# A change to a kernel

A Trainium2 kernel in raw Bass. Each change is traced through the code before it is run; then its result is given, and at the end why.

## The inputs

From the reference program:

~~~python
kernel_name = 'mk_decoder_preln_d1_seqx_r8_4970b2'
~~~

The reference program's inputs, by name, type and shape:

~~~text
x: float32 [4, 256, 256]
ctx_1024: float32 [4, 256, 128]
L0_attn_Wq: float32 [2048, 256]
L0_attn_Wk: float32 [512, 256]
L0_attn_Wv: float32 [512, 256]
L0_attn_Wo: float32 [256, 2048]
L0_xattn_in_proj_w: float32 [256, 128]
L0_xattn_conv_w: float32 [256, 4]
L0_xattn_conv_b: float32 [256]
L0_xattn_x_proj_w: float32 [40, 256]
L0_xattn_dt_proj_w: float32 [256, 8]
L0_xattn_dt_proj_b: float32 [256]
L0_xattn_A_log: float32 [256, 16]
L0_xattn_D: float32 [256]
L0_ffn_wq_gate: int32 [704, 256]
L0_ffn_s_gate: float32 [704]
L0_ffn_wq_up: int32 [704, 256]
L0_ffn_s_up: float32 [704]
L0_ffn_wq_down: int32 [256, 704]
L0_ffn_s_down: float32 [256]
~~~

## The kernel

This version passes the check below. Parts that the changes do not touch are left out, as marked.

~~~python
from contextlib import ExitStack
import numpy as np
import concourse.bass as bass
from concourse import mybir
F32 = mybir.dt.float32
BF16 = mybir.dt.bfloat16
F16 = mybir.dt.float16
I32 = mybir.dt.int32
ALU = mybir.AluOpType
ACT = mybir.ActivationFunctionType
AX = mybir.AxisListType
P = 128
B, S, HID = 4, 256, 256
H, KVH, HD = 32, 8, 64
GRP = H // KVH
TB = S // P
KT = HID // P
UNITS = B * KVH
GC = (GRP + 2) * HD
HALF = HD // 2
KG = P // HALF
GROUPS = UNITS // KG
NS = 16
DM = 128
DI = 256
EB = DI // P
DC = 4
DR = 8
XR = DR + 2 * NS
L = B * S
HF = 704
HT = -(-HF // P)
HP = [min(P, HF - P * i) for i in range(HT)]
EPS = 1e-5
ZERO_POINT = 128.0
MASKED = -3.0e38
TWICE = (10, 14, 18, 22, 25, 26)
SCANS = [0 if u < 5 or u == UNITS - 1 else 2 if u in TWICE else 1 for u in range(UNITS)]
LAST_PAIRS = {UNITS - 4: (0,), UNITS - 3: (1, 2), UNITS - 2: (3,)}
DOWN_AT = (12, 16, 19, 20, 23, 24)
NPAR = DC + 3 + NS
def fill_order():
    order = [("k", 0), ("q", 0), ("q", 1), ("v", 0), ("q", 2)]
    for u in range(UNITS):
        if u % KG == 1 and u // KG + 1 < GROUPS:
            order.append(("k", u // KG + 1))
        if u % KG == 2 and u // KG + 1 < GROUPS:
            order.append(("v", u // KG + 1))
        if u + 3 < UNITS:
            order.append(("q", u + 3))
    return order
FILLS = fill_order()
FILL_AT = {f: i for i, f in enumerate(FILLS)}
ROPES = [f for f in FILLS if f[0] != "v"]
ROPE_AT = {f: i for i, f in enumerate(ROPES)}
def fill_bank(f):
    return FILL_AT[f] % 2 if FILL_AT[f] < 4 else 0
def scans(u):
    at = sum(SCANS[:u])
    return range(at, at + SCANS[u])
def decoder_layer(nc, x, ctx_t, wqkv_t, wo_t, cos_t, sin_t, inproj_t, ssm_par, xproj_t, dtproj_t,
                  wgate_t, wup_t, wdown_t, s_gate, s_up, s_down, bc_scratch, out):
    ctx = ExitStack()
    with ctx:
        def sb(name, shape, dt=F32):
            return ctx.enter_context(nc.sbuf_tensor(name, shape, dt))
        def sem(name):
            return ctx.enter_context(nc.semaphore(name))
        LAST = B - 1
        wq = sb("wq", [P, KT, KVH, 2, P])
        wk = sb("wk", [P, KT, 2, 2, P])
        wv = sb("wv", [P, KT, KVH * HD])
        wo = sb("wo", [P, H // 2, HID])
        wgu_i = sb("wgu_i", [P, KT, HF], I32)
        wgu = sb("wgu", [P, 2, KT, HF], F16)
        wdn_i = sb("wdn_i", [P, HT, HID], I32)
        wdn = wdn_i[:].bitcast(F32)
        sgu = sb("sgu", [P, 2, HT])
        sdn = sb("sdn", [P, HID])
        cos_s = sb("cos_s", [P, 2, S])
        sin_s = sb("sin_s", [P, 2, S])
        xs = sb("xs", [P, B * TB, HID])
        x1 = sb("x1", [P, B * TB, HID])
        xt_all = sb("xt_all", [P, KT, L])
        stats = sb("stats", [P, B * TB, 6])
        mv = sb("mv", [P, B * TB, 2])
        rstd = sb("rstd", [P, B * TB])
        mv1 = sb("mv1", [P, B * TB, 2])
        rstd1 = sb("rstd1", [P, B * TB])
        nmr1 = sb("nmr1", [P, B * TB])
        mv2 = sb("mv2", [P, TB, 2])
        rstd2 = sb("rstd2", [P, TB])
        half = sb("half", [P, B * TB])
        eps = sb("eps", [P, TB])
        ident = sb("ident", [P, P])
        ident_b = sb("ident_b", [P, P], BF16)
        mask_diag = sb("mask_diag", [P, GRP * P], BF16)
        rc = sb("rc", [P, 2, 2, S])
        rs = sb("rs", [P, 2, S])
        qt = sb("qt", [P, 2, GRP // 2, S])
        kt = sb("kt", [P, 2, KG, S])
        vv = sb("vv", [P, 2, TB, KG * HD])
        nmax = sb("nmax", [P, 2, 2 * GRP])
        rsum = sb("rsum", [P, 2, 2 * GRP])
        rinv = sb("rinv", [P, 2, 2 * GRP])
        prob0 = sb("prob0", [P, 2, GRP, P])
        prob1 = sb("prob1", [P, 2, GRP, S])
        pt = sb("pt", [P, 3, 4 * P])
        rep_s = sb("rep_s", [P, 2, 4 * P])
        attn_t = sb("attn_t", [P, H // 2, S])
        par = sb("par", [P, EB, NPAR])
        a_neg = sb("a_neg", [P, EB, NS])
        a_exp = sb("a_exp", [P, EB, NS])
        inproj = sb("inproj", [P, DI])
        xproj = sb("xproj", [P, EB, XR])
        dtproj = sb("dtproj", [DR, DI])
        delta = sb("delta", [P, EB, L])
        du = sb("du", [P, EB, L])
        y = sb("y", [P, EB, L])
        decay = sb("decay", [P, 2, L])
        state = sb("state", [P, 2, L])
        bc = sb("bc", [P, 2, 2, L])
        ctxs = bc[:, 0, 0, :]
        u_s = bc[:, 1, :, :]
        xdbl = attn_t[:].rearrange("p a s -> p (a s)")[0:XR, 3 * L:4 * L]
        wide_first = wgu[:].rearrange("p w k n -> p (w k n)").bitcast(F32)[:, 0:2 * GRP * HD].rearrange(
            "p (c k) -> p c k", k=HD)
        wide_later = x1[:, LAST * TB:B * TB, :].rearrange("p t n -> p (t n)").rearrange("p (c k) -> p c k", k=HD)
        rwide = lambda u: wide_first if u < KVH else wide_later
        raw = prob0[:].rearrange("p a b s -> p (a b s)")
        cos_raw = raw[:, 0:TB * P].rearrange("p (t n) -> p t n", t=TB)
        sin_raw = raw[:, TB * P:2 * TB * P].rearrange("p (t n) -> p t n", t=TB)
        sz = kt[:, 0, 0:TB, :]
        gz = kt[:, 0, TB:2 * TB, :]
        xh2 = qt[:, 0, :, :]
        xh2_t = qt[:, 1, :, :].rearrange("p t n -> p (t n)").bitcast(F16).rearrange("p (c k n) -> p c k n", c=2, k=KT)
        gate = rc[:, 0, :, :]
        hid_t = prob1[:].rearrange("p a b s -> p (a b s)")[:, 0:HT * S].rearrange(
            "p (h s) -> p h s", h=HT)
        ps_so = ctx.enter_context(nc.psum_tensor("ps_so", [P, 4, 512], F32))
        ps_s, ps_o = ps_so[:, 0:3, :], ps_so[:, 3, :]
        ps_r = ctx.enter_context(nc.psum_tensor("ps_r", [P, 2, 512], F32))
        ps_p = ctx.enter_context(nc.psum_tensor("ps_p", [P, 2, 512], F32))
        ssm_in, tab_in, wo_in, ffn_in = (sem(n) for n in ("ssm_in", "tab_in", "wo_in", "ffn_in"))
        x_in = [sem("x_in0"), sem("x_in1")]
        wq_in = [sem(f"wq_in{g}") for g in range(KVH)]
        wk_in = [sem(f"wk_in{j}") for j in range(2)]
        wv_in = sem("wv_in")
        q_sp = [sem(f"q_sp{r}") for r in range(2)]
        q_pool = [sem(f"q_pool{r}") for r in range(2)]
        k_sp = [sem(f"k_sp{r}") for r in range(2)]
        k_pool = [sem(f"k_pool{r}") for r in range(2)]
        k_first = [sem("k_first_sp"), sem("k_first_pool")]
        k_in = [sem(f"k_in{r}") for r in range(2)]
        tab_ps, tab_sb = sem("tab_ps"), sem("tab_sb")
        up_in = sem("up_in")
        act_warm = sem("act_warm")
        ctx_in, par_in = sem("ctx_in"), sem("par_in")
        bc_out, bc_in0, bc_in1, out_done = (sem(n) for n in ("bc_out", "bc_in0", "bc_in1", "out_done"))
        bc_in = [bc_in0, bc_in1]
        consts = sem("consts")
        ln_stat, ln_rstd, ln_x = sem("ln_stat"), sem("ln_rstd"), sem("ln_x")
        xt_ps, xt_sb = sem("xt_ps"), sem("xt_sb")
        v_chain, p_chain = sem("v_chain"), sem("p_chain")
        inp_ps, tap_done, conv_done, u_done = sem("inp_ps"), sem("tap_done"), sem("conv_done"), sem("u_done")
        xdbl_ps, xdbl_sb, dt_ps, dt_v = sem("xdbl_ps"), sem("xdbl_sb"), sem("dt_ps"), sem("dt_v")
        sp_e, sp_w, sp_l, a_done = sem("sp_e"), sem("sp_w"), sem("sp_l"), sem("a_done")
        sp_c = sem("sp_c")
        ssm_ready = sem("ssm_ready")
        proj_done = sem("proj_done")
        score_done = sem("score_done")
        even_done = sem("even_done")
        pt_done = sem("pt_done")
        pv_done = sem("pv_done")
        wo_done = sem("wo_done")
        rope_mul = sem("rope_mul")
        v_copied = sem("v_copied")
        nmax_done = sem("nmax_done")
        rinv_done = sem("rinv_done")
        pt_copied = sem("pt_copied")
        exp_done = sem("exp_done")
        attn_copied = sem("attn_copied")
        rope_add = sem("rope_add")
        wide_done, rep_done, rep_copied = sem("wide_done"), sem("rep_done"), sem("rep_copied")
        decay_done = sem("decay_done")
        decay_free = sem("decay_free")
        drive_done = sem("drive_done")
        hc_done = sem("hc_done")
        y_sum = [sem(f"y_sum{e}") for e in range(EB)]
        x1_done = sem("x1_done")
        st1_done = sem("st1_done")
        r1_done = sem("r1_done")
        sz_done, gz_done = sem("sz_done"), sem("gz_done")
        gt_ps, x2_done, st2_done, r2_done = sem("gt_ps"), sem("x2_done"), sem("st2_done"), sem("r2_done")
        xh2_done, x2t_ps, x2t_sb = sem("xh2_done"), sem("x2t_ps"), sem("x2t_sb")
        bn2_done = sem("bn2_done")
        gu_ps, gate_done, hid_done = sem("gu_ps"), sem("gate_done"), sem("hid_done")
        dn_ps, res_done = sem("dn_ps"), sem("res_done")
        wq_done = sem("wq_done")
        x2lo_done = sem("x2lo_done")
        w_k = wqkv_t[:, :, GRP * HD:(GRP + 1) * HD].rearrange("(k p) (j g) (two i) -> k j two p g i", k=KT, j=2, two=2)
        w_q = wqkv_t[:, :, 0:GRP * HD].rearrange("(k p) g (h two i) -> k g two p h i", k=KT, two=2, i=HALF)
        def load_wq(queue, g):
            with nc.allow_non_contiguous_dma(reason="weights by the halves of a head, once"):
                for k in range(KT):
                    for c in range(2):
                        queue.dma_start(wq[:, k, g, c, :].rearrange("p (h i) -> p h i", i=HALF), w_q[k, g, c]
                                        ).then_inc(wq_in[g], 16)
        q_moves, k_moves = GRP, KG
        def move_q(queue, u, heads, landed):
            r = ROPE_AT["q", u]
            queue.wait_ge(rope_add, r + 1)
            if u >= 2:
                queue.wait_ge(score_done, 3 * (u - 1))
            for h in heads:
                for c in range(2):
                    to = (h % 2) * HD + c * HALF
                    queue.dma_start(qt[to:to + HALF, u % 2, h // 2, :], rc[h * HALF:(h + 1) * HALF, r % 2, c, :]
                                    ).then_inc(landed[u % 2], 16)
        def move_first_k(queue, c):
            queue.wait_ge(rope_add, 1)
            for to in (0, HD):
                queue.dma_start(kt[to + c * HALF:to + (c + 1) * HALF, 0, 0, :], rc[0:HALF, 0, c, :]
                                ).then_inc(k_first[c], 16)
        def k_sp_due(j):
            return 16 * (k_moves * (j // 2 + 1) - (2 if j % 2 == 0 else 0))
        def move_k(queue, j, heads, landed):
            r = ROPE_AT["k", j]
            queue.wait_ge(rope_add, r + 1)
            if j >= 2:
                queue.wait_ge(score_done, 3 * KG * (j - 1))
            for i in heads:
                for c in range(2):
                    queue.dma_start(kt[c * HALF:(c + 1) * HALF, j % 2, i, :],
                                    rc[i * HALF:(i + 1) * HALF, r % 2, c, :]).then_inc(landed[j % 2], 16)
        block = ctx.enter_context(nc.Block())
        @block.sync
        def _(sp):
            sp.dma_start(xs[:, 0:TB, :], x[0:S, :].rearrange("(t p) n -> p t n", p=P)).then_inc(x_in[0], 16)
            with nc.allow_non_contiguous_dma(reason="weights by the halves of a head, once"):
                def load_wk(j):
                    for k in range(KT):
                        for c in range(2):
                            sp.dma_start(wk[:, k, j, c, :].rearrange("p (g i) -> p g i", i=HALF), w_k[k, j, c]
                                         ).then_inc(wk_in[j], 16)
                load_wk(0)
                load_wq(sp, 0)
                load_wq(sp, 1)
                for k in range(KT):
                    sp.dma_start(wv[:, k, :].rearrange("p (g d) -> p g d", d=HD),
                                 wqkv_t[k * P:(k + 1) * P, :, (GRP + 1) * HD:GC]).then_inc(wv_in, 16)
                sp.dma_start(xproj[:], xproj_t.rearrange("(e p) n -> p e n", p=P)).then_inc(ssm_in, 16)
                sp.dma_start(dtproj[:], dtproj_t).then_inc(ssm_in, 16)
            def double_k(j):
                sp.wait_ge(k_sp[j % 2], k_sp_due(j))
                sp.wait_ge(k_pool[j % 2], 16 * k_moves * (j // 2 + 1))
                i = 0 if j else 1
                sp.dma_start(kt[HD:P, j % 2, i:, :], kt[0:HD, j % 2, i:, :]).then_inc(k_in[j % 2], 16)
            def load_bc(n):
                for c in range(2):
                    sp.dma_start(bc[:, n % 2, c, :], bc_scratch[c * NS + n:c * NS + n + 1, :].to_broadcast([P, L])
                                 ).then_inc(bc_in[n % 2], 16)
            full = P * (HT - 1)
            def load_ffn(u):
# ... lines 265 to 279 left out
                                     ).then_inc(ffn_in, 16)
                elif u == 13:
                    sp.wait_ge(wq_done, 1)
                    sp.dma_start(wgu_i[:], wup_t.rearrange("(k p) n -> p k n", p=P)).then_inc(up_in, 16)
            load_wq(sp, 2)
            move_first_k(sp, 0)
            move_q(sp, 0, range(GRP // 2), q_sp)
            move_k(sp, 0, range(1, KG // 2), k_sp)
            load_wq(sp, 4)
            double_k(0)
            move_q(sp, 1, range(GRP // 2), q_sp)
            with nc.allow_non_contiguous_dma(reason="weights by the halves of a head, once"):
                load_wk(1)
            for u in range(UNITS):
                if u + 2 < UNITS:
                    move_q(sp, u + 2, range(GRP // 2), q_sp)
                if u % KG == 2 and u // KG + 1 < GROUPS:
                    double_k(u // KG + 1)
                if u < 3:
                    load_wq(sp, 5 + u)
                if u == 1:
                    sp.wait_ge(xdbl_sb, 2)
                    sp.dma_start(bc_scratch, xdbl[DR:XR, :]).then_inc(bc_out, 16)
                if u == 2:
                    sp.wait_ge(bc_out, 16)
                    load_bc(0)
                if u == 2:
                    sp.dma_start(wo[:], wo_t.rearrange("(k p) n -> p k n", p=P)).then_inc(wo_in, 16)
                load_ffn(u)
                for v in scans(u - 1) if u else ():
                    if v % 2 == 1 and v // 2 + 2 < NS:
                        sp.wait_ge(hc_done, v + 1)
                        load_bc(v // 2 + 2)
                if u % KG == 1 and u // KG + 1 < GROUPS:
                    move_k(sp, u // KG + 1, range(KG // 2), k_sp)
                if u == 4:
                    sp.wait_ge(ssm_ready, 5)
                    load_bc(1)
            for b in range(B):
                sp.wait_ge(res_done, b + 1)
                sp.dma_start(out[b, :, :].rearrange("(t p) n -> p t n", p=P),
                             x1[:, b * TB:(b + 1) * TB, :]).then_inc(out_done, 16)
            sp.wait_ge(out_done, 16 * B)
        @block.gpsimd
        def _(pool):
            nc.gpsimd.memset(half[:], -0.5).then_inc(consts, 1)
            nc.gpsimd.memset(eps[:], EPS).then_inc(consts, 1)
            nc.gpsimd.memset(ident[:], 0.0).then_inc(consts, 1)
            nc.gpsimd.memset(ident_b[:], 0.0).then_inc(consts, 1)
            nc.gpsimd.memset(mask_diag[:], 0.0).then_inc(consts, 1)
            pool.wait_ge(consts, 5)
            for m in (ident, ident_b):
                nc.gpsimd.affine_select(out=m[:], in_=m[:], compare_op=ALU.not_equal, fill=1.0, base=0,
                                        pattern=[[-1, P]], channel_multiplier=1).then_inc(consts, 1)
            m0 = mask_diag[:].rearrange("p (h k) -> p h k", h=GRP)
            nc.gpsimd.affine_select(out=m0, in_=m0, compare_op=ALU.is_ge, fill=MASKED, base=0,
                                    pattern=[[0, GRP], [-1, P]], channel_multiplier=1).then_inc(consts, 1)
            def ln_rstds(lo, hi, step):
                r = rstd[:, lo * TB:hi * TB]
                pool.wait_ge(ln_stat, hi * TB)
                nc.gpsimd.tensor_scalar(r, mv[:, lo * TB:hi * TB, 1], EPS, 1.0, ALU.add, ALU.mult).then_inc(p_chain, 1)
                pool.wait_ge(p_chain, step)
                nc.gpsimd.tensor_tensor(r, r, half[:, lo * TB:hi * TB], ALU.pow).then_inc(ln_rstd, 1)
            ln_rstds(0, 1, 1)
            def add_rope(f):
                r = ROPE_AT[f]
                pool.wait_ge(rope_mul, 2 * (r + 1))
                nc.gpsimd.tensor_tensor(rc[:, r % 2, :, :], rc[:, r % 2, :, :], rs[:], ALU.add).then_inc(rope_add, 1)
            def add_y(v):
                pool.wait_ge(hc_done, v + 1)
                if v >= 2:
                    pool.wait_ge(y_sum[v % 2], 16 * (v // 2))
                nc.gpsimd.dma_start(y[:, v % 2, :], state[:, v % 2, :], accum_op=ALU.add).then_inc(y_sum[v % 2], 16)
            add_rope(("k", 0))
            move_first_k(nc.gpsimd, 1)
            add_rope(("q", 0))
            move_q(nc.gpsimd, 0, range(GRP // 2, GRP), q_pool)
            move_k(nc.gpsimd, 0, range(KG // 2, KG), k_pool)
            add_rope(("q", 1))
            move_q(nc.gpsimd, 1, range(GRP // 2, GRP), q_pool)
            ln_rstds(1, B, 2)
            def x1_rstd(lo, hi, step):
                r = rstd1[:, lo * TB:hi * TB]
                pool.wait_ge(st1_done, hi * TB)
                nc.gpsimd.tensor_scalar(r, mv1[:, lo * TB:hi * TB, 1], EPS, 1.0, ALU.add, ALU.mult
                                        ).then_inc(p_chain, 1)
                pool.wait_ge(p_chain, step)
                nc.gpsimd.tensor_tensor(r, r, half[:, lo * TB:hi * TB], ALU.pow).then_inc(r1_done, 1)
            for u in range(UNITS):
                for v in scans(u - 1)[:1] if u else ():
                    add_y(v)
                if u + 2 < UNITS:
                    add_rope(("q", u + 2))
                    move_q(nc.gpsimd, u + 2, range(GRP // 2, GRP), q_pool)
                for v in scans(u - 1)[1:] if u else ():
                    add_y(v)
                if u % KG == 1 and u // KG + 1 < GROUPS:
                    add_rope(("k", u // KG + 1))
                    move_k(nc.gpsimd, u // KG + 1, range(KG // 2, KG), k_pool)
                if u == UNITS - 3:
                    x1_rstd(0, LAST, 3)
            def ffn_rstd(b):
                pool.wait_ge(st2_done, b * TB + TB)
                nc.gpsimd.tensor_tensor(rstd2[:], mv2[:, :, 1], eps[:], ALU.add).then_inc(p_chain, 1)
                pool.wait_ge(p_chain, b + (4 if b < 2 else 5))
                nc.gpsimd.tensor_tensor(rstd2[:], rstd2[:], half[:, 0:TB], ALU.pow).then_inc(r2_done, 1)
            ffn_rstd(0)
            ffn_rstd(1)
            x1_rstd(LAST, B, 6)
            ffn_rstd(2)
            ffn_rstd(3)
        @block.scalar
        def _(act):
            def copy_v(j):
                act.wait_ge(proj_done, FILL_AT["v", j] + 1)
                if j >= 2:
                    act.wait_ge(pv_done, KG * (j - 1))
                nc.scalar.activation(vv[:, j % 2, :, :],
                                     ps_p[:, fill_bank(("v", j)), :].rearrange("p (t n) -> p t n", t=TB), ACT.Copy
                                     ).then_inc(v_copied, 1)
            def exps(u, part):
                act.wait_ge(nmax_done, u * 3 + 3 - part)
                r = u % 2
                for k in range(GRP if part == 0 else 2):
                    if part == 0:
                        o, i, c = prob0[:, r, k, :], ps_s[:, 0, k * P:(k + 1) * P], k
                        head = k - GRP
                    else:
                        c = GRP + 2 * (part - 1) + k
                        head = 2 * k + part - 1
                        o, i = prob1[:, r, c - GRP, :], ps_s[:, part, k * S:(k + 1) * S]
                    nc.scalar.activation(o, i, ACT.Exp, bias=nmax[:, r, c:c + 1],
                                         accum_out=rsum[:, r, GRP + head:GRP + head + 1]).then_inc(exp_done, 1)
            def copy_pt(u, fill):
                act.wait_ge(pt_done, u * 3 + fill + 1)
                nc.scalar.activation(pt[:, fill, :], ps_r[:, fill % 2, :], ACT.Copy).then_inc(pt_copied, 1)
            def widen(u):
                act.wait_ge(rinv_done, u + 1)
                if u >= 1:
                    act.wait_ge(rep_done, u)
                nc.scalar.activation(rwide(u), rinv[:, u % 2, :].rearrange("p (c k) -> p c k", k=1).to_broadcast(
                    [P, 2 * GRP, HD]), ACT.Copy).then_inc(wide_done, 1)
            def copy_rep(u):
                act.wait_ge(rep_done, u + 1)
                if u >= 2:
                    act.wait_ge(attn_copied, u - 1)
                nc.scalar.activation(rep_s[:, u % 2, :], ps_r[:, 1, :], ACT.Copy).then_inc(rep_copied, 1)
            def decays(v):
                if v == 0:
                    act.wait_ge(ssm_ready, 5)
                    act.wait_ge(bc_out, 16)
                act.wait_ge(decay_free, v + 1)
                nc.scalar.activation(
                    decay[:, v % 2, :].rearrange("p (b s) -> p b s", b=B)[:, :, 1:],
                    delta[:, v % 2, :].rearrange("p (b s) -> p b s", b=B)[:, :, 1:],
                    ACT.Exp, scale=a_neg[:, v % 2, v // 2:v // 2 + 1]).then_inc(decay_done, 1)
            nc.scalar.dma_start(inproj[:], inproj_t).then_inc(ctx_in, 16)
            nc.scalar.dma_start(ctxs, ctx_t).then_inc(ctx_in, 16)
            nc.scalar.dma_start(cos_raw, cos_t[:, 0:P].rearrange("(t p) n -> p t n", p=P)).then_inc(tab_in, 16)
            with nc.allow_non_contiguous_dma(reason="the sines of the upper halves, once"):
                pick = sin_t[:, 0:2 * P].rearrange("(t p) (h two i) -> t two p h i", p=P, two=2, i=HALF)
                for t in range(TB):
                    nc.scalar.dma_start(sin_raw[:, t, :].rearrange("p (h i) -> p h i", i=HALF), pick[t, 1]
                                        ).then_inc(tab_in, 16)
            nc.scalar.dma_start(par[:], ssm_par.rearrange("(e p) n -> p e n", p=P)).then_inc(par_in, 16)
# ... lines 445 to 447 left out
            def first_tap(e):
                act.wait_ge(par_in, 16)
                act.wait_ge(inp_ps, 2 * e + 2)
                nc.scalar.activation(du[:, e, :].rearrange("p (h n) -> p h n", h=2), ps_so[:, 2 * e:2 * e + 2, :],
                                     ACT.Identity, bias=par[:, e, DC:DC + 1], scale=par[:, e, DC - 1:DC]
                                     ).then_inc(tap_done, 1)
            def copy_xt(b):
                act.wait_ge(xt_ps, b + 1)
                src = ps_r[:, 0, :] if b == 0 else ps_p[:, 1, :]
                nc.scalar.activation(xt_all[:, :, b * S:(b + 1) * S], src.rearrange("p (k s) -> p k s", k=KT), ACT.Copy
                                     ).then_inc(xt_sb, 1)
            def silu_u(e):
                act.wait_ge(conv_done, (DC - 1) * (e + 1))
                nc.scalar.activation(u_s[:, e, :], du[:, e, :], ACT.Silu).then_inc(u_done, 1)
            copy_xt(0)
            first_tap(0)
# ... lines 464 to 481 left out
            def prepare_scan(u):
                if u < EB:
                    e = u
                    act.wait_ge(dt_v, 2 * (e + 1))
                    nc.scalar.activation(decay[:, e, :], delta[:, e, :], ACT.Abs).then_inc(sp_e, 1)
                    act.wait_ge(sp_e, 2 * e + 1)
                    nc.scalar.activation(decay[:, e, :], decay[:, e, :], ACT.Exp, scale=-1.0).then_inc(sp_e, 1)
                if u == EB:
                    for e in range(EB):
                        act.wait_ge(sp_w, e + 1)
                        nc.scalar.activation(y[:, e, :], state[:, e, :], ACT.Ln).then_inc(sp_l, 1)
            def unit(u):
                nxt = u + 1 < UNITS
                copy_pt(u, 0)
                copy_pt(u, 1)
                for v in scans(u)[:1]:
                    decays(v)
                if nxt:
# ... lines 500 to 507 left out
                if nxt:
                    widen(u + 1)
                for v in scans(u)[1:]:
                    decays(v)
                if 1 <= u < B:
# ... lines 513 to 518 left out
            def silu_z(b):
                if b:
                    act.wait_ge(gz_done, b)
                for t in range(TB):
                    i = b * TB + t
                    nc.scalar.activation(sz[:, t, :], x1[:, i, :], ACT.Silu, bias=nmr1[:, i:i + 1],
                                         scale=rstd1[:, i:i + 1]).then_inc(sz_done, 1)
            def copy_x2t(b):
                act.wait_ge(x2t_ps, b + 1)
                nc.scalar.activation(xh2_t[:, 0, :, :], ps_r[:, 1, :].rearrange("p (k s) -> p k s", k=KT),
                                     ACT.Copy).then_inc(x2t_sb, 1)
            def gates(b):
                for i in range(HT):
                    act.wait_ge(gu_ps, b * HT + i + 1)
                    if b or i >= 2:
                        act.wait_ge(hid_done, b * HT + i - 1)
                    m = HP[i]
                    nc.scalar.activation(gate[0:m, i % 2, :], ps_s[0:m, i % 3, 0:S], ACT.Silu,
                                         scale=sgu[0:m, 0, i:i + 1]).then_inc(gate_done, 1)
            def ffn(b):
                if b + 2 < B:
                    if b + 2 == LAST:
                        act.wait_ge(r1_done, 4)
                    silu_z(b + 2)
                gates(b)
                if b < LAST:
                    copy_x2t(b + 1)
# ... lines 546 to 553 left out
        def _(dve):
            chain = [0]
            def then(ins):
                chain[0] += 1
                ins.then_inc(v_chain, 1)
                dve.wait_ge(v_chain, chain[0])
            dve.sem_inc(x1_done, 1)
            def ln_stats(lo, hi):
                for i in range(lo * TB, hi * TB):
                    nc.vector.bn_stats(stats[:, i, :], xs[:, i, :]).then_inc(v_chain, 1)
                chain[0] += (hi - lo) * TB
                dve.wait_ge(v_chain, chain[0])
                for i in range(lo * TB, hi * TB):
                    nc.vector.bn_aggr(mv[:, i, :], stats[:, i, :]).then_inc(ln_stat, 1)
            def ln_apply(lo, hi, step):
                dve.wait_ge(ln_rstd, step)
                dve.wait_ge(ln_stat, hi * TB)
                for i in range(lo * TB, hi * TB):
                    nc.vector.tensor_scalar(x1[:, i, :], xs[:, i, :], mv[:, i, 0:1], rstd[:, i:i + 1],
                                            ALU.subtract, ALU.mult).then_inc(ln_x, 1)
            dve.wait_ge(x_in[0], 16)
            ln_stats(0, 1)
            ln_apply(0, 1, 1)
            def rope(f):
                r, ps = ROPE_AT[f], ps_p[:, fill_bank(f), :].rearrange("p (c s) -> p c s", c=2)
                dve.wait_ge(proj_done, FILL_AT[f] + 1)
                if r >= 2:
                    kind, i = ROPES[r - 2]
                    if kind == "q":
                        dve.wait_ge(q_sp[i % 2], 16 * q_moves * (i // 2 + 1))
                        dve.wait_ge(q_pool[i % 2], 16 * q_moves * (i // 2 + 1))
                    else:
                        if i == 0:
                            dve.wait_ge(k_first[0], 16 * 2)
                            dve.wait_ge(k_first[1], 16 * 2)
                        dve.wait_ge(k_sp[i % 2], k_sp_due(i))
                        dve.wait_ge(k_pool[i % 2], 16 * k_moves * (i // 2 + 1))
                if r >= 1:
                    dve.wait_ge(rope_add, r)
                if f[0] == "q":
                    nc.vector.tensor_tensor(rc[:, r % 2, :, :], ps, cos_s[:], ALU.mult).then_inc(rope_mul, 1)
                    nc.vector.tensor_tensor(rs[:], ps[:, ::-1, :], sin_s[:], ALU.mult).then_inc(rope_mul, 1)
                else:
                    nc.vector.scalar_tensor_tensor(rc[:, r % 2, :, :], ps, HD ** 0.5, cos_s[:], ALU.mult, ALU.mult
                                                   ).then_inc(rope_mul, 1)
                    nc.vector.scalar_tensor_tensor(rs[:], ps[:, ::-1, :], HD ** 0.5, sin_s[:], ALU.mult, ALU.mult
                                                   ).then_inc(rope_mul, 1)
            def negmax(u):
                for part in (2, 1, 0):
                    dve.wait_ge(score_done, u * 3 + 3 - part)
                    k, c = (GRP, 0) if part == 0 else (2, GRP + 2 * (part - 1))
                    nc.vector.tensor_reduce(nmax[:, u % 2, c:c + k],
                                            ps_s[:, part, :].rearrange("p (k s) -> p k s", k=k),
                                            AX.X, ALU.max, negate=True).then_inc(nmax_done, 1)
            def reciprocals(u):
                dve.wait_ge(exp_done, u * 8 + 8)
                if u >= 2:
                    dve.wait_ge(wide_done, u - 1)
                nc.vector.reciprocal(rinv[:, u % 2, :], rsum[:, u % 2, :]).then_inc(rinv_done, 1)
            def convolve(e, lags):
                dve.wait_ge(tap_done, e + 1)
                dve.wait_ge(inp_ps, 2 * e + 2)
                acc = du[:, e, :].rearrange("p (b s) -> p b s", b=B)
                src = ps_so[:, 2 * e:2 * e + 2, :].rearrange("p h (b s) -> p (h b) s", b=B // 2)
                for lag in lags:
                    if lag > 1:
                        dve.wait_ge(conv_done, (DC - 1) * e + lag - 1)
                    nc.vector.scalar_tensor_tensor(acc[:, :, lag:], src[:, :, 0:S - lag],
                                                   par[:, e, DC - 1 - lag:DC - lag], acc[:, :, lag:],
                                                   ALU.mult, ALU.add).then_inc(conv_done, 1)
            def add_dt(i):
                e, h = divmod(i, 2)
                dve.wait_ge(dt_ps, i + 1)
                nc.vector.tensor_scalar(delta[:, e, h * 512:(h + 1) * 512], ps_p[:, 1, :],
                                        par[:, e, DC + 1:DC + 2], None, ALU.add).then_inc(dt_v, 1)
            dve.wait_ge(par_in, 16)
            convolve(0, (1,))
            dve.wait_ge(tab_sb, 4)
            rope(("k", 0))
            rope(("q", 0))
            convolve(0, range(2, DC))
            convolve(1, range(1, DC))
            rope(("q", 1))
            negmax(0)
            dve.wait_ge(x_in[1], 16)
            ln_stats(1, B)
            ln_apply(1, B, 2)
            reciprocals(0)
            def prepare_scan(g):
                if g == 1:
                    dve.wait_ge(a_done, 1)
                    nc.vector.tensor_scalar(a_neg[:], a_exp[:], -1.0, None, ALU.mult).then_inc(ssm_ready, 1)
                if g in (1, 2):
                    e = g - 1
                    dve.wait_ge(sp_e, 2 * (e + 1))
                    nc.vector.tensor_scalar(state[:, e, :], decay[:, e, :], 1.0, None, ALU.add).then_inc(sp_w, 1)
                    dve.wait_ge(sp_w, e + 1)
                    nc.vector.scalar_tensor_tensor(decay[:, e, :], state[:, e, :], 1.0, decay[:, e, :],
                                                   ALU.subtract, ALU.subtract).then_inc(sp_c, 1)
                if g >= 3:
                    e = g - 3
                    dve.wait_ge(sp_c, e + 1)
                    dve.wait_ge(sp_l, e + 1)
                    then(nc.vector.tensor_tensor(y[:, e, :], y[:, e, :], decay[:, e, :], ALU.subtract))
                    then(nc.vector.scalar_tensor_tensor(delta[:, e, :], delta[:, e, :], 0.0, y[:, e, :],
                                                        ALU.max, ALU.add))
                    dve.wait_ge(u_done, e + 1)
                    nc.vector.tensor_tensor(du[:, e, :], delta[:, e, :], u_s[:, e, :], ALU.mult
                                            ).then_inc(ssm_ready, 1)
                    nc.vector.tensor_scalar(y[:, e, :], u_s[:, e, :], par[:, e, DC + 2:DC + 3], None, ALU.mult
                                            ).then_inc(ssm_ready, 1)
                    nc.vector.memset(decay[:, e, :].rearrange("p (b s) -> p b s", b=B)[:, :, 0:1], 0.0
                                     ).then_inc(decay_free, 1)
            def drive(v):
                n = v // 2
                dve.wait_ge(bc_in[n % 2], (n // 2 + 1) * 32)
                if v >= 2:
                    dve.wait_ge(y_sum[v % 2], 16 * (v // 2))
                nc.vector.tensor_tensor(state[:, v % 2, :], du[:, v % 2, :], bc[:, n % 2, 0, :], ALU.mult
                                        ).then_inc(drive_done, 1)
            def scan(v):
                dve.wait_ge(drive_done, v + 1)
                dve.wait_ge(decay_done, v + 1)
                nc.vector.tensor_tensor_scan(state[:, v % 2, :], decay[:, v % 2, :], state[:, v % 2, :], 0.0,
                                             ALU.mult, ALU.add).then_inc(decay_free, 1)
            def times_c(v):
                dve.wait_ge(decay_free, v + 3)
                nc.vector.tensor_tensor(state[:, v % 2, :], state[:, v % 2, :], bc[:, (v // 2) % 2, 1, :], ALU.mult
                                        ).then_inc(hc_done, 1)
            def scale_attn(u):
                b, g = divmod(u, KVH)
                dve.wait_ge(pv_done, u + 1)
                dve.wait_ge(rep_copied, u + 1)
                if b:
                    dve.wait_ge(wo_done, u - KVH + 1)
                nc.vector.tensor_tensor(attn_t[:, 2 * g:2 * g + 2, :], ps_o[:].rearrange("p (k s) -> p k s", k=2),
                                        rep_s[:, u % 2, :].rearrange("p (k s) -> p k s", k=2), ALU.mult
                                        ).then_inc(attn_copied, 1)
            def add_attention(b):
                dve.wait_ge(wo_done, KVH * (b + 1))
                nc.vector.tensor_tensor(x1[:, b * TB:(b + 1) * TB, :], ps_p[:, 1, :].rearrange("p (t n) -> p t n", t=TB),
                                        xs[:, b * TB:(b + 1) * TB, :], ALU.add).then_inc(x1_done, 1)
            def dequantise_gate():
                dve.wait_ge(ffn_in, 16 * 8)
                nc.vector.tensor_scalar(wgu[:, 0, :, :], wgu_i[:], ZERO_POINT, None, ALU.subtract
                                        ).then_inc(wq_done, 1)
            def dequantise_up():
                dve.wait_ge(up_in, 16)
                nc.vector.tensor_scalar(wgu[:, 1, :, :], wgu_i[:], ZERO_POINT, None, ALU.subtract
                                        ).then_inc(wq_done, 1)
            def dequantise_down(i):
                m = HP[i]
                dve.wait_ge(ffn_in, 16 * 8)
                nc.vector.scalar_tensor_tensor(wdn[0:m, i, :], wdn_i[0:m, i, :], ZERO_POINT,
                                               sdn[0:m, :], ALU.subtract, ALU.mult).then_inc(wq_done, 1)
            def x1_stats(lo, hi):
                dve.wait_ge(x1_done, 1 + hi)
                for i in range(lo * TB, hi * TB):
                    nc.vector.bn_stats(stats[:, i, :], x1[:, i, :]).then_inc(v_chain, 1)
                chain[0] += (hi - lo) * TB
                dve.wait_ge(v_chain, chain[0])
                for i in range(lo * TB, hi * TB):
                    nc.vector.bn_aggr(mv1[:, i, :], stats[:, i, :]).then_inc(st1_done, 1)
            def x1_nmr(lo, hi, step):
                dve.wait_ge(r1_done, step)
                nc.vector.scalar_tensor_tensor(nmr1[:, lo * TB:hi * TB], mv1[:, lo * TB:hi * TB, 0], -1.0,
                                               rstd1[:, lo * TB:hi * TB], ALU.mult, ALU.mult
                                               ).then_inc(r1_done, 1)
            def unit(u):
                todo = scans(u)
                if u + 2 < UNITS:
                    rope(("q", u + 2))
                if u == 0:
                    add_dt(0)
                if u == 1:
                    add_dt(3)
                if u:
                    scale_attn(u - 1)
                if u + 1 < UNITS:
                    negmax(u + 1)
                if u == 0:
                    add_dt(1)
                    add_dt(2)
                if u in (2 * KVH, 3 * KVH):
                    add_attention(u // KVH - 2)
                if u == UNITS - KVH // 2:
                    add_attention(LAST - 1)
                if 1 <= u < 5:
                    prepare_scan(u)
                for v in todo[:1]:
                    drive(v)
                    scan(v)
                if u % KG == 1 and u // KG + 1 < GROUPS:
                    rope(("k", u // KG + 1))
                if u + 1 < UNITS:
                    reciprocals(u + 1)
                for v in todo[:1]:
                    times_c(v)
                for v in todo[1:]:
                    drive(v)
                    scan(v)
                    times_c(v)
                if u == 11:
                    dequantise_gate()
                if u == 15:
                    dequantise_up()
                if u in DOWN_AT:
                    dequantise_down(DOWN_AT.index(u))
                if u == UNITS - 5:
                    x1_stats(0, LAST - 1)
                if u == UNITS - 4:
                    x1_stats(LAST - 1, LAST)
                if u == UNITS - 2:
                    x1_nmr(0, LAST, 1)
            def gate_z(b):
                dve.wait_ge(sz_done, b * TB + TB)
                if b:
                    dve.wait_ge(gt_ps, b)
                nc.vector.tensor_tensor(gz, y[:, :, b * S:(b + 1) * S], sz, ALU.mult).then_inc(gz_done, 1)
            def sum_x2(b):
                dve.wait_ge(gt_ps, b + 1)
                nc.vector.tensor_tensor(xs[:, b * TB:(b + 1) * TB, :],
                                        ps_r[:, 0, :].rearrange("p (t n) -> p t n", t=TB),
                                        x1[:, b * TB:(b + 1) * TB, :], ALU.add).then_inc(x2_done, 1)
                dve.wait_ge(x1_done, 2)
                dve.wait_ge(x2_done, b + 1)
                for t in range(TB):
                    nc.vector.bn_stats(stats[:, t, :], xs[:, b * TB + t, :]).then_inc(bn2_done, 1)
                dve.wait_ge(x1_done, 2)
                dve.wait_ge(bn2_done, b * TB + TB)
                for t in range(TB):
                    nc.vector.bn_aggr(mv2[:, t, :], stats[:, t, :]).then_inc(st2_done, 1)
            def norm_x2(b):
                dve.wait_ge(r2_done, b + 1)
                dve.wait_ge(st2_done, b * TB + TB)
                for t in range(TB):
                    nc.vector.tensor_scalar(xh2[:, t, :], xs[:, b * TB + t, :], mv2[:, t, 0:1],
                                            rstd2[:, t:t + 1], ALU.subtract, ALU.mult).then_inc(xh2_done, 1)
            def split_x2(b):
                dve.wait_ge(x2t_sb, b + 1)
                nc.vector.tensor_tensor(xh2_t[:, 1, :, :], ps_r[:, 1, :].rearrange("p (k s) -> p k s", k=KT),
                                        xh2_t[:, 0, :, :], ALU.subtract).then_inc(x2lo_done, 1)
            def hidden(b, i):
                m = HP[i]
                dve.wait_ge(gate_done, b * HT + i + 1)
                if i == 0 and b:
                    dve.wait_ge(dn_ps, b * TB)
                nc.vector.scalar_tensor_tensor(hid_t[0:m, i, :], ps_s[0:m, i % 3, S:2 * S],
                                               sgu[0:m, 1, i:i + 1], gate[0:m, i % 2, :],
                                               ALU.mult, ALU.mult).then_inc(hid_done, 1)
            def result(b):
                dve.wait_ge(dn_ps, b * TB + TB)
                nc.vector.tensor_tensor(x1[:, b * TB:(b + 1) * TB, :], ps_p[:, :, 0:HID],
                                        xs[:, b * TB:(b + 1) * TB, :], ALU.add).then_inc(res_done, 1)
            def ffn(b):
                for i in range(HT):
                    hidden(b, i)
                    if i == 0 and b < LAST:
                        norm_x2(b + 1)
                    if i == 2 and b == 0:
                        x1_stats(LAST, B)
                    if i == 3 and b + 2 < B:
                        gate_z(b + 2)
                if b < LAST:
# ... lines 818 to 826 left out
            for e in range(EB):
                dve.wait_ge(y_sum[e], 16 * NS)
            gate_z(0)
            sum_x2(0)
# ... lines 831 to 841 left out
            def transpose_x(b):
                o = ps_r[:, 0, :] if b == 0 else ps_p[:, 1, :]
                pe.wait_ge(ln_x, TB * (b + 1))
                if b == 1:
                    pe.wait_ge(dt_v, 2 * EB)
                elif b:
                    pe.wait_ge(xt_sb, b)
                for k in range(KT):
                    for t in range(TB):
                        last = nc.tensor.transpose(o[:, k * S + t * P:k * S + (t + 1) * P],
                                                   x1[:, b * TB + t, k * P:(k + 1) * P], ident[:])
                last.then_inc(xt_ps, 1)
            def project_ctx(e, halves):
                pe.wait_ge(ctx_in, 32)
                for h in halves:
                    nc.tensor.matmul(ps_so[:, 2 * e + h, :], inproj[:, e * P:(e + 1) * P],
                                     ctxs[:, h * 512:(h + 1) * 512], start=True, stop=True).then_inc(inp_ps, 1)
            def project_dt(i):
                e, h = divmod(i, 2)
                pe.wait_ge(xdbl_sb, 2)
                if i:
                    pe.wait_ge(dt_v, i)
                nc.tensor.matmul(ps_p[:, 1, :], dtproj[:, e * P:(e + 1) * P], xdbl[0:DR, h * 512:(h + 1) * 512],
                                 start=True, stop=True).then_inc(dt_ps, 1)
# ... lines 866 to 905 left out
                def dot(bank, col, h, t, keys, start=False):
                    lo = (h % 2) * HD
                    return nc.tensor.matmul(ps_s[:, bank, col:col + keys],
                                            qt[lo:lo + HD, r, h // 2, t * P:(t + 1) * P],
                                            kt[lo:lo + HD, j % 2, u % KG, 0:keys], start=start, stop=False)
                def mask(bank):
                    if bank == 0:
                        o, m = ps_s[:, 0, :], mask_diag[:]
                    else:
                        o = ps_s[:, bank, :].rearrange("p (h t k) -> p h t k", h=2, t=TB)[:, :, 1, :]
                        m = mask_diag[:, 0:2 * P].rearrange("p (h k) -> p h k", h=2)
                    nc.tensor.matmul(o, ident_b[:], m, start=False, stop=True).then_inc(score_done, 1)
# ... lines 918 to 953 left out
            def replicate(u):
                pe.wait_ge(wide_done, u + 1)
                pe.wait_ge(pt_copied, u * 3 + 2)
                for pair in range(GRP // 2):
                    for t in range(TB):
                        c = t * GRP + 2 * pair
                        src = rwide(u)[:, c:c + 2, :].rearrange("p o k -> p (o k)")
                        last = nc.tensor.transpose(ps_r[:, 1, pair * S + t * P:pair * S + (t + 1) * P],
                                                   src, ident[:])
                last.then_inc(rep_done, 1)
# ... lines 964 to 1051 left out
            def transpose_gz(b):
                pe.wait_ge(gz_done, b + 1)
                if b == 0:
                    pe.wait_ge(pt_copied, 3 * UNITS)
                else:
                    pe.wait_ge(x2_done, b)
                for lt in range(TB):
                    for et in range(EB):
                        last = nc.tensor.transpose(ps_r[:, 0, lt * HID + et * P:lt * HID + (et + 1) * P],
                                                   gz[:, et, lt * P:(lt + 1) * P], ident[:])
                last.then_inc(gt_ps, 1)
            def transpose_x2(b):
                pe.wait_ge(xh2_done, b * TB + TB)
                if b:
                    pe.wait_ge(x2lo_done, b)
                else:
                    pe.wait_ge(rep_copied, UNITS)
                for k in range(KT):
                    for t in range(TB):
                        last = nc.tensor.transpose(ps_r[:, 1, k * S + t * P:k * S + (t + 1) * P],
                                                   xh2[:, t, k * P:(k + 1) * P], ident[:])
                last.then_inc(x2t_ps, 1)
# ... lines 1074 to 1101 left out
            def ffn(b):
                gate_up(b, range(0, 4))
                if b < LAST:
                    transpose_x2(b + 1)
                gate_up(b, range(4, HT))
                if b + 2 < B:
                    transpose_gz(b + 2)
                down(b)
# ... lines 1110 to 1125 left out
def kernel(x, ctx_1024, L0_attn_Wq, L0_attn_Wk, L0_attn_Wv, L0_attn_Wo, L0_xattn_in_proj_w, L0_xattn_conv_w,
# ... lines 1127 to 1135 left out
    cos_t = (np.tile(cos, (1, 2 * (GRP + 1))) * scale).astype(np.float32)
    sin_t = (np.tile(np.concatenate([-sin, sin], 1), (1, GRP + 1)) * scale).astype(np.float32)
# ... lines 1138 to 1160 left out
    args = [nc.dram_tensor(k, v.shape, mybir.dt.from_np(v.dtype), kind="ExternalInput").ap()
            for k, v in arrays.items()]
    bc_scratch = nc.dram_tensor("bc_scratch", (2 * NS, L), F32, kind="Internal").ap()
    out = nc.dram_tensor("out", (B, S, HID), F32, kind="ExternalOutput").ap()
# ... lines 1165 to 1168 left out
~~~

## The check

Each version is built for the chip and then run in the instruction-level simulator with its race detector on. The run must end, and the outputs must be finite and agree with the reference within bounds. A version can fail by a data race, a semaphore race, a deadlock, NaN or inf, wrong values, a read of memory that it has not written, or a refusal by the build. The simulator fills memory that was never written with NaN and refuses most reads of bytes that still belong to an earlier tile. The race detector takes semaphore waits and drains, with what follows from them, as order. Queue order serves between TensorE's matmuls and transposes, except in the row-tile case below; on another engine it does not order a compute instruction's write after an earlier compute instruction's read, whatever the distance. It also counts as data races, when nothing orders them, two engines on one PSUM bank and 32-partition quadrant, reads included; two matmuls from different row tiles of one tiling mode into one bank and quadrant; and two Pool instructions in which different Q7 cores both read or both write the same 16 partitions, the cores being counted from each operand's start partition. A wait on an engine's compute instruction covers its earlier compute instructions. Most reads of SBUF or PSUM bytes last written under another tensor's name are refused, padding included.

## Change 1, to the kernel above

~~~diff
--- before.py
+++ after.py
@@ -350,6 +350,15 @@
                 if v >= 2:
                     pool.wait_ge(y_sum[v % 2], 16 * (v // 2))
                 nc.gpsimd.dma_start(y[:, v % 2, :], state[:, v % 2, :], accum_op=ALU.add).then_inc(y_sum[v % 2], 16)
+            def drive(v):
+                n = v // 2
+                pool.wait_ge(ssm_ready, 5)
+                pool.wait_ge(bc_in[n % 2], (n // 2 + 1) * 32)
+                if v >= 2:
+                    pool.wait_ge(y_sum[v % 2], 16 * (v // 2))
+                    pool.wait_ge(hc_done, v - 1)
+                nc.gpsimd.tensor_tensor(state[:, v % 2, :], du[:, v % 2, :], bc[:, n % 2, 0, :], ALU.mult
+                                        ).then_inc(drive_done, 1)
             add_rope(("k", 0))
             move_first_k(nc.gpsimd, 1)
             add_rope(("q", 0))
@@ -368,6 +377,8 @@
             for u in range(UNITS):
                 for v in scans(u - 1)[:1] if u else ():
                     add_y(v)
+                for v in scans(u)[:1]:
+                    drive(v)
                 if u + 2 < UNITS:
                     add_rope(("q", u + 2))
                     move_q(nc.gpsimd, u + 2, range(GRP // 2, GRP), q_pool)
@@ -667,8 +678,7 @@
             def drive(v):
                 n = v // 2
                 dve.wait_ge(bc_in[n % 2], (n // 2 + 1) * 32)
-                if v >= 2:
-                    dve.wait_ge(y_sum[v % 2], 16 * (v // 2))
+                dve.wait_ge(y_sum[v % 2], 16 * (v // 2))
                 nc.vector.tensor_tensor(state[:, v % 2, :], du[:, v % 2, :], bc[:, n % 2, 0, :], ALU.mult
                                         ).then_inc(drive_done, 1)
             def scan(v):
@@ -741,7 +751,6 @@
                 if 1 <= u < 5:
                     prepare_scan(u)
                 for v in todo[:1]:
-                    drive(v)
                     scan(v)
                 if u % KG == 1 and u // KG + 1 < GROUPS:
                     rope(("k", u // KG + 1))
~~~

### Trace

1. The hunks.
 - Hunk 1 adds a Pool `drive(v)`. It reads `du`, `bc[:, n % 2, 0, :]`, writes `state[:, v % 2, :]`, waits on `ssm_ready`, `bc_in`, `y_sum`, `hc_done`, and increments `drive_done`.
 - Hunk 2 calls it in Pool's unit loop for `scans(u)[:1]`, after the first `add_y`, before `add_rope`.
 - Hunk 3 makes the vector `drive` wait on `y_sum` unconditionally.
 - Hunk 4 drops `drive(v)` from the vector loop over `todo[:1]`; the loop over `todo[1:]` keeps its own.

2. Numbering. `SCANS` is 0 for units 0-4, so units 5-9 hold v=0..4. Unit 10 holds 5,6; unit 11 holds 7; 12 holds 8; 13 holds 9; 14 holds 10,11. Further on, 25 holds 24,25, 26 holds 26,27, and unit 30 holds 31. Pool now drives every first scan; the vector engine drives 6, 11, 16, 21, 25, 27.

3. Is the Pool operation legal and initialised? All operands are SBUF F32 on 128 partitions from partition 0, so each Q7 core keeps its own 16; no PSUM is involved. `du` is written in `prepare_scan` with `ssm_ready` increments. One increment comes at g=1 and two each at g=3 and 4, total 5, and `pool.wait_ge(ssm_ready, 5)` takes them all. The old `state` readers (ScalarE `Ln`, the `sp_c` instruction) were waited for by `sp_l` and `sp_c` before those increments. `bc` arrives by two DMAs of 16, matching `(n // 2 + 1) * 32`. This closes.

4. Does the new Pool blocking make a cycle? At u=5 Pool stops for `ssm_ready` 5, produced in vector unit 4. That unit needs `rope(("q", 6))`, whose earlier Pool additions and moves precede Pool's u=5, and `negmax(5)`, whose q was moved at Pool u=3. SP's `load_bc(1)` at u=4 needs the same `ssm_ready`. At u=27, drive(28) needs `load_bc(14)`, issued in SP u=26 after `hc_done` 26 and after q 28, which Pool u=26 adds. At u=26, drive(26) waits for add_y(24), issued just above it. The printed lines show no cycle; the unseen parts of `load_ffn`, `scores` and `unit` are not guessed.

5. Is the overwrite of `state` ordered? For v=7, `y_sum[1]` must reach 48, covering add_y of 1, 3, 5, and `hc_done` must reach 6, covering times_c(5). The buffer is free. A later `load_bc` waits for `hc_done` of the odd scan, which follows the scan and hence, if `drive_done` means what it says, Pool's `bc` read.

6. Hunk 3: for v=6, the first vector drive left, the bound is 48, from add_y of 0, 2, 4, all issued by Pool u=10. No v below 2 reaches this function, so dropping the condition changes no executed wait.

7. Can `drive_done` be met by the wrong engine? `scan(v)` waits `dve.wait_ge(drive_done, v + 1)`. With single scans, drive(1) on Pool stands behind add_y(0), which waits `hc_done` 1, after scan(0). So increments 1 through 6 are fixed in order: drive(5) follows add_y(4).

8. Unit 10 on the vector engine: scan(5), then times_c(5) giving `hc_done`=6, then drive(6), then scan(6) waiting `drive_done` >= 7. Pool u=11 meanwhile: add_y(5) waits `hc_done` 6, then drive(7) waits `bc_in[1]` at 64 (n=3), `y_sum[1]` at 48 and `hc_done` at 6. n=3 was loaded after `hc_done` 4. Does any of these follow drive(6)? The DMA of add_y(5) needs only times_c(5), which is before drive(6). add_y(6), which would order it, is issued by Pool only after drive(7) and `move_q`. Nothing orders them.

9. Thus with six earlier increments, the seventh can come from drive(6) on the vector engine or drive(7) on Pool. If Pool's comes first, scan(6) starts with drive(6) not known complete; the Trainium skill warns that queue order on the vector engine does not make a read-after-write safe. In time the DMA usually delays drive(7), so values would probably be right, but the detector judges by order. The same pattern recurs at units 14/15, 18/19, 22/23, 25/26 and 26/27.

10. Weighing: operands, buffer reuse and progress close on the printed lines. The ambiguous wait at scan(6) exists on every schedule because no wait orders drive(7) after drive(6). A data race on `state` is only its consequence. The forecast is a semaphore race on `drive_done`.

Verdict before the run: it fails with a semaphore race (chance of passing: 5 in 100).

### Result

The version failed with a semaphore race.

~~~text
SemaphoreRace: Pool (I-630) increments semaphore 180:drive_done from 7 to 8 and is not ordered after DVE (I-2342)'s wait for it >= 7, which can be met by DVE (I-2340) (incremented it to 7) and also by this update: on hardware the wait may pass after either.
~~~

## Trying a fix

Steps 8 and 9 found it. Pool's I-630 is `drive(7)`, raising `drive_done` from 7 to 8; DVE's I-2342 is `scan(6)`'s wait for 7, and I-2340 is `drive(6)`. The repair tried here puts each Pool increment after all `v` earlier ones, at every engine handover.

~~~diff
--- before.py
+++ after.py
@@ -354,4 +354,5 @@
                 n = v // 2
                 pool.wait_ge(ssm_ready, 5)
+                pool.wait_ge(drive_done, v)
                 pool.wait_ge(bc_in[n % 2], (n // 2 + 1) * 32)
                 if v >= 2:
~~~

Pool's `drive(7)` now follows the increment to 7, so `scan(6)` can count only `drive(6)`; the other handovers get the same order. The new risk is a deadlock. `drive(6)` needs `add_y(4)`, issued in Pool's unit 10, and `drive(27)` needs `add_y(25)`, issued in unit 26, both before the new wait. The next `add_rope` needs a later vector unit anyway. A hidden second race is the remaining doubt. Chance of passing: 90 in 100.

The patched version passed the check.

The run confirms that the race on `drive_done` is gone and that no deadlock or second race follows; the patched version was not run on a chip. The patch cures the fault. It gives up any overlap of a Pool drive with the vector drive just before it, at six handovers. Placing Pool's `drive(v)` after the second `add_y` loop should also serve, since `add_y(6)` waits for `hc_done` 7; that was not run.

## Why change 1 failed

The check names a semaphore race as a failure. An increment that a wait for at least a count did not count, and by which that wait can also be met in place of one it counted, must be ordered after that wait, or after the increments it counted. Before the change every drive was on the vector engine, each issued after the previous scan's wait.

Chip harm is not run: whether Pool's drive, behind a DMA, could finish before the vector engine's is not settled.

The trace in hindsight. The forecast was right. Step 8 decided it: it went through the waits of Pool's drive and found none that follows the vector drive; `ssm_ready` 5, which it leaves out, was already met in vector unit 4. Step 9's list of recurrences recounts correctly. Its remark that the DMA usually delays drive(7) is a guess about timing and is not run. Step 4 left the unseen parts of `load_ffn`, `scores` and `unit` open; the patched version keeps Pool's placement and finishes, which settles the progress doubt for the simulator.

To carry over. When some increments of a counting semaphore move to another engine, check for each wait whether the other engine's next increment can arrive before the intended one; if no wait orders them, the sum no longer names the producer.
